# A change to a kernel

A Trainium2 kernel in raw Bass. Each change is traced through the code before it is run; then its result is given, and at the end why.

## The inputs

From the reference program:

~~~python
kernel_name = 'mk_flamingo_gated_d1_seqx_r2_4f3292'
~~~

The reference program's inputs, by name, type and shape:

~~~text
x: float32 [4, 1024, 1024]
ctx_2048: float32 [4, 1024, 1024]
g_xattn: float32 [1]
g_ffn: float32 [1]
L0_xattn_w: float32 [1024]
L0_xattn_u: float32 [1024]
L0_ffn_W0: float32 [4096, 1024]
L0_ffn_bias0: float32 [4096]
L0_ffn_W1: float32 [1024, 4096]
L0_ffn_bias1: float32 [1024]
~~~

## The kernel

This version passes the check below. Parts that the changes do not touch are left out, as marked.

~~~python
from contextlib import ExitStack
import numpy as np
import concourse.bass as bass
from concourse import mybir
ALU = mybir.AluOpType
ACT = mybir.ActivationFunctionType
F32 = mybir.dt.float32
F16 = mybir.dt.float16
P = 128
B, L, H, N = 4, 1024, 1024, 4096
CB = H // P
TILES = L // P
HALF = 512
HT = HALF // P
UNITS = 2 * CB
NB = N // P
Q = 4
# ... lines 18 to 21 left out
BANKS = 3
RING1, RING2 = 5, 3
EPS = 1e-5
W_SCALE = 1024.0
U_MAX = 88.0
SEED = 1e-30
QUARTER = HALF // 2
FIRST = 3 * CB
LAST = FIRST + (B - 1) * UNITS
def chunk(n):
    ch, c = divmod(n, CB)
    if ch < 2:
        return 0, 0, QUARTER * ch, QUARTER, c
    return (ch - 1) // 2, (ch - 1) % 2, 0, HALF, c
LAG = 25
# ... lines 37 to 44 left out
MEAN_SLOT = {}
VAR_AFTER, DEV_AFTER, SCALE_AFTER = 6, 8, 11
# ... lines 47 to 55 stand in the diff
        UNIT_SLOT[FIRST + i] = at + k
    for i in range(HT):
# ... lines 58 to 64 left out
        at, n, T = EXTRA + SLOTS * b, FIRST + UNITS * b, TILES * (b + 1)
# ... lines 66 to 81 left out
MEAN_AT = {k: half for half, k in MEAN_SLOT.items()}
VAR_AT = {k + VAR_AFTER: half for half, k in MEAN_SLOT.items()}
# ... lines 84 to 93 stand in the diff
STORE_POS = {g: i for i, g in enumerate(STORE_ORDER)}
STORE_POS.update({g: g for g in range(NB, 2 * NB)})
STORE_AT = {3 + 19 * i // 10: g for i, g in enumerate(STORE_ORDER)}
# ... lines 97 to 100 left out
def ring_slot(g):
    if g < NB:
        return g % RING1, g // RING1
    slot = (g - NB) % RING2
    return slot, (g - NB) // RING2 + len(range(slot, NB, RING1))
def build(nc, x, xT, vT, consts, wrow, w0, w1, out):
    x2_dram = nc.dram_tensor("x2_dram", (B, CB, P, 2, HALF), F32).ap()
    x2_view = x2_dram.rearrange("b (h c) p u t -> b c u p h t", h=2)
    norms_dram = nc.dram_tensor("norms_dram", (2 * B, HT, P, 2), F32).ap()
    var_dram = nc.dram_tensor("var_dram", (2 * B, 2, HALF), F32).ap()
    parts_dram = nc.dram_tensor("parts_dram", (2 * STEPS, P, 2 * Q * 1024), F16).ap()
    with ExitStack() as ctx:
        def sb(name, shape, dt=F32):
            return ctx.enter_context(nc.sbuf_tensor(name, shape, dt))
        def ps(name, shape, dt=F32):
            return ctx.enter_context(nc.psum_tensor(name, shape, dt))
        def sem(name):
            return ctx.enter_context(nc.semaphore(name))
        def sems(name, n=2):
            return [sem(f"{name}{i}") for i in range(n)]
        share = sb("share", [P, P])
        ident, ident16 = sb("ident", [P, P]), sb("ident16", [P, P], F16)
        small = sb("small", [P, 2 + 3 * CB + NB + B * CB])
        gates, w_, u_ = small[:, 0:2], small[:, 2:2 + CB], small[:, 2 + CB:2 + 2 * CB]
# ... lines 125 to 144 stand in the diff
        seeds, state = sb("seeds", [P, B, CB, 2]), sb("state", [P, CB, 2])
        X2 = sb("X2", [P, UNITS, HALF])
        XT = sb("XT", [P, CB, L], F16)
        DT = sb("DT", [P, NB, L], F16)
        stage = sb("stage", [P, RING2, 1024])
# ... lines 150 to 155 stand in the diff
        acc = [accs[:, i, :] for i in range(BANKS)]
        front = [ps(f"front{i}", [P, 2, HALF]) for i in range(2)]
        back = ps("back", [P, CB, P], F16)
        s_const, s_wrow = sem("s_const"), sem("s_wrow")
        s_pool0, s_dve0, s_act0 = (sem(f"s_{n}") for n in ("pool0", "dve0", "act0"))
        x_landed, v4_landed, v_landed = sems("x_landed", HT), sems("v4_landed", 4), sems("v_landed")
        xT_landed = sems("xT_landed", 8)
# ... lines 163 to 170 stand in the diff
        seeded, ev_done, q_done, p_done, den_done, num_done, rec_done, saved = (
            sem(n) for n in ("seeded", "ev_done", "q_done", "p_done", "den_done", "num_done", "rec_done", "saved"))
        x2t_done, xt_done, xt_copied = sem("x2t_done"), sem("xt_done"), sem("xt_copied")
        sum_done, mean_done, centred, squared, added, var_done, dev_ready, dev_done, scaled = (
            sem(n) for n in ("sum_done", "mean_done", "centred", "squared", "added", "var_done", "dev_ready",
                             "dev_done", "scaled"))
        var_stored, var_landed, dev_stored, dev_landed = (
            sem(n) for n in ("var_stored", "var_landed", "dev_stored", "dev_landed"))
        hi_done, ws_done, lo_done = sem("hi_done"), sem("ws_done"), sem("lo_done")
        mm_done, acc_drained, out_added = sem("mm_done"), sem("acc_drained"), sem("out_added")
        block = ctx.enter_context(nc.Block())
        def unit_banks(n):
            if n >= 2 * CB:
                pair = front[n % 2]
# ... lines 185 to 194 stand in the diff
            i = g if g < LAG else 8 + g - LAG
            if i < 4:
# ... lines 197 to 217 left out
        def _(sp):
            def load_x(T):
                half, slot = T // HT, T % HT if T < TILES else T % 2
                if HT <= T < TILES + 2:
                    sp.wait_ge(kt_done, CB * (1 if T < HT + 2 else 2 if T < TILES else 3))
                if T >= TILES + 2:
                    sp.wait_ge(bn_done[0], 2 * (T - 1))
                sp.dma_start(xin[:, slot, :], x[T]).then_inc(x_landed[slot], 16)
            def store_norms(T):
                sp.wait_ge(rstd_done[0], T + 1)
                sp.dma_start(norms_dram[T // HT, T % HT], mv[:, 0, T % 2, :]).then_inc(norms_stored[T % 2], 16)
            def load_norms(half):
# ... lines 230 to 233 left out
                else:
                    sp.wait_ge(kt_done, FIRST)
                row = norms_dram[half:half + 1].rearrange("o a p k -> o (a p k)")
                sp.dma_start(xin[:, 2 + half % 2, :], row.to_broadcast([P, 2 * HALF])).then_inc(norms_landed[half % 2], 16)
            def load_v(n):
                b, h, off, w, c = chunk(n)
                if n < 2 * CB:
                    if n >= 4:
                        sp.wait_ge(ev_done, n - 3)
                    sp.dma_start(V4[:, n % 4, :], vT[b, c][:, off:off + w]).then_inc(v4_landed[n % 4], 16)
                else:
                    sp.wait_ge(ev_done, max(n - 1, 2 * CB))
                    sp.dma_start(V[:, n % 2, :], vT[b, CB * h + c]).then_inc(v_landed[n % 2], 16)
            def load_xT(n):
                b, h, off, w, c = chunk(n)
# ... lines 249 to 261 left out
            def store_x2(n):
                b, h, _, _, c = chunk(n)
                i = CB * h + c
                sp.wait_ge(x2_done, n + 1)
                sp.dma_start(x2_dram[b, i // 2], X2[:, i - 1:i + 1, :]).then_inc(x2_stored[b % 2], 16)
            def load_piece(g):
                slot, n = ring_slot(g)
                if n:
                    sp.wait_ge(lo_done, NB if g < NB + RING2 and g >= NB else g - (RING1 if g < NB else RING2) + 1)
                src = w0[g] if g < NB else w1[g - NB]
                sp.dma_start(ring[slot], src).then_inc(wst_landed[slot], 16)
# ... lines 273 to 293 left out
            def store_out(b, s):
# ... lines 295 to 301 stand in the diff
            for g in range(RING1):
                load_piece(g)
            for n in range(2, 4):
                load_v(n)
# ... lines 306 to 317 left out
            for g in BEHIND:
                load_piece(g + RING1)
# ... lines 320 to 327 stand in the diff
                        if k == NB - Q + 1:
# ... lines 329 to 349 left out
                        load_xT(14 + K)
# ... lines 351 to 369 stand in the diff
                        if T + 2 < TILES * B:
                            load_x(T + 2)
                    if K - 3 in LN1_AT and LN1_AT[K - 3] >= TILES and LN1_AT[K - 3] % HT == HT - 1:
                        load_norms(LN1_AT[K - 3] // HT)
                    if K - 1 in VAR_AT:
                        half = VAR_AT[K - 1]
                        sp.wait_ge(dev_ready, half - 1)
                        sp.dma_start(var_dram[half, 0:1], total[0:1, half % 2, :]).then_inc(var_stored, 16)
# ... lines 378 to 413 left out
            for slot in range(2):
                sp.wait_ge(out_stored[slot], 16 * HT * B)
        @block.gpsimd
        def _(pool):
# ... lines 418 to 424 stand in the diff
            nc.gpsimd.affine_select(out=ident[:, :], in_=ident[:, :], compare_op=ALU.not_equal, fill=1.0,
# ... lines 426 to 434 stand in the diff
                    pool.wait_ge(saved, CB * (b + n // CB - 1 if b == 0 else b + 1) + c + 1)
                nc.gpsimd.tensor_copy(S[:, n % 2, :, 0], state[:, c, :] if h or off else seeds[:, b, c, :])\
                    .then_inc(seeded, 1)
            def rstd_of(i, T):
                pool.wait_ge(ve_done[i], T + 1)
                to = mv[:, 0, T % 2, 1:2] if i == 0 and T >= TILES else rstd[:, i, T % 2, 1:2]
# ... lines 441 to 449 stand in the diff
                if n >= FIRST and c:
                    pool.wait_ge(x2_done, n + 1)
                    if c == 1 and half >= 4:
                        pool.wait_ge(scaled, CB * (half - 3))
                    if c > 1:
                        pool.wait_ge(sum_done, (CB - 1) * (half - 2) + c - 1)
                    nc.gpsimd.tensor_tensor(total[:, half % 2, :], X2[:, CB * h + c - 1, :] if c == 1 else
                                            total[:, half % 2, :], slot, ALU.add).then_inc(sum_done, 1)
                if h == 0:
                    if n >= CB:
                        pool.wait_ge(seeded, n + 1 if b == 0 else n - CB + 1)
                    nc.gpsimd.tensor_copy(state[:, c, :], S[:, n % 2, :, w]).then_inc(saved, 1)
                if n + 2 < LAST:
# ... lines 463 to 471 stand in the diff
                if half > 2:
                    pool.wait_ge(dev_stored, 16 * (half - 2))
                nc.gpsimd.tensor_tensor(tokens[:, 1, :], tokens[:, 0, :], power[:, :].to_broadcast([P, HT]), ALU.pow)\
                    .then_inc(dev_done, 1)
            for n in range(2):
                seed(n)
# ... lines 478 to 487 stand in the diff
            rstd_of(0, 3)
            for g in BEHIND:
                lo_piece(g)
            for b in range(B):
                for k in range(0 if b else -EXTRA, SLOTS):
# ... lines 493 to 501 left out
                            rstd_of(1, T)
# ... lines 503 to 509 stand in the diff
                        residual(n)
# ... lines 511 to 514 left out
                    if b == 0 and GROUPS1 - Q <= k < GROUPS1:
                        lo_piece(NB + k - GROUPS1 + Q)
                    if b == 0 and GROUPS1 <= k < SLOTS - 2 * Q and k % (2 * Q) < Q:
                        lo_piece(NB + Q * ((k - GROUPS1) // (2 * Q) + 1) + k % Q)
# ... lines 519 to 535 stand in the diff
                    act.wait_ge(kt_done, n + 1)
                else:
                    act.wait_ge(k_ready, n - FIRST + 1)
                if n == 0:
                    act.wait_ge(s_dve0, 6)
                lack = 1 if b and h else 0
                bank = unit_banks(n)[0]
# ... lines 543 to 554 stand in the diff
                    act.wait_ge(added, CB * (half - 2) + c - 1)
                nc.scalar.activation(front[1][:, c % 2, :], X2[:, CB * (half % 2) + c, :], ACT.Square)\
# ... lines 557 to 560 left out
            def hi_piece(g):
                s = g // Q
                slot, n = ring_slot(g)
                act.wait_ge(wst_landed[slot], 16 * (n + 1))
                if LAG <= g < NB:
                    act.wait_ge(mm_done, AT[1, g - LAG + 8] + 1)
                    stored(act, g - LAG + 8)
                elif s >= STEPS:
                    v = s - STEPS
                    act.wait_ge(mm_done, EXTRA + (GROUPS1 - Q * (2 - v) + Q if v < 2 else GROUPS1 + 2 * (v - 1)))
                    if v >= 2:
                        stored(act, g - 2 * Q)
# ... lines 573 to 580 stand in the diff
                if quarter and nb in (8, 16, 24):
                    stored(act, {8: 6, 16: 7, 24: 24}[nb])
                nc.scalar.activation(DT[:, nb, QUARTER * quarter:QUARTER * (quarter + 1)],
                                     acc[m % BANKS][:, 0:QUARTER], ACT.Gelu,
                                     bias=b0[:, nb:nb + 1], scale=1.0 / W_SCALE).then_inc(acc_drained, 1)
            def gelu(b, k):
# ... lines 587 to 589 left out
                nc.scalar.activation(DT[:, nb, HALF * half:HALF * (half + 1)], acc[m % BANKS], ACT.Gelu,
                                     bias=b0[:, nb:nb + 1], scale=1.0 / W_SCALE).then_inc(acc_drained, 1)
            def round_e(b, g):
# ... lines 593 to 595 left out
                    act.wait_ge(out_added, 2 * CB * b + g - 1)
# ... lines 597 to 613 stand in the diff
                    K = EXTRA + SLOTS * b + k
                    if (b, k) in ((0, NB), (1, 0)):
                        for slot in range(8):
                            act.wait_ge(w_stored[slot], 32 * (NB // 8) * (b + 1))
                    if b == 0 and NB <= k < 2 * NB - Q and k % Q == 0:
                        load_parts((k - NB) // Q + 1, EXTRA + k)
                    if b and k % (2 * Q) == 0 and not (b == B - 1 and k == SLOTS - 2 * Q):
                        load_parts((k // (2 * Q) + 1) % (2 * STEPS),
                                   EXTRA + GROUPS * b if k == 0 else group_of(b, k - 1) + 1)
# ... lines 623 to 630 stand in the diff
                    if K in CENTRE_AT:
# ... lines 632 to 642 left out
                    if b == 0 and GROUPS1 - Q - 1 <= k < GROUPS1 - 1:
                        hi_piece(NB + k - GROUPS1 + Q + 1)
                    if b == 0 and GROUPS1 - 1 <= k < SLOTS - 2 * Q - 1 and (k + 1) % (2 * Q) < Q:
# ... lines 646 to 656 stand in the diff
                    nc.vector.bn_stats(stats[:, i, h, :], halves[h]).then_inc(bn_done[i], 1)
                dve.wait_ge(bn_done[i], 2 * T + 2)
                nc.vector.bn_aggr(mv[:, i, T % 2, :], stats[:, i, :, :].rearrange("p h k -> p (h k)"))\
                    .then_inc(mv_done[i], 1)
                dve.wait_ge(mv_done[i], T + 1)
                nc.vector.tensor_scalar(rstd[:, i, T % 2, 0:1], mv[:, i, T % 2, 1:2], EPS, None, ALU.add)\
                    .then_inc(ve_done[i], 1)
# ... lines 664 to 693 stand in the diff
                    dve.wait_ge(xt_done, T - 1)
                nc.vector.tensor_scalar(xhs[T % 2], token_banks(T).rearrange("p h c -> p (h c)"),
                                        mv[:, 1, T % 2, 0:1], rstd[:, 1, T % 2, 1:2],
                                        ALU.subtract, ALU.mult).then_inc(xh_ready, 1)
            def keys(n):
                b, h, _, _, c = chunk(n)
                half, i = 2 * b + h, CB * h + c
                E = unit_banks(n)[0]
# ... lines 702 to 708 stand in the diff
                else:
                    dve.wait_ge(y_done, n - 1)
# ... lines 711 to 713 left out
                nc.vector.tensor_tensor(E, X2[:, i, :], m, ALU.subtract).then_inc(kc_done, 1)
                dve.wait_ge(kc_done, at)
                nc.vector.tensor_tensor(E, E, r, ALU.mult).then_inc(ks_done, 1)
                dve.wait_ge(ks_done, at)
                nc.vector.scalar_tensor_tensor(E, ramp, wp[:, c:c + 1], E, ALU.mult, ALU.add).then_inc(k_ready, 1)
            def unit(n):
                j, w, c = n % 2, chunk(n)[3], n % CB
                E, EV = unit_banks(n)
                S_p, S_q = S[:, j, 0, :], S[:, j, 1, :]
                if n < 2 * CB:
                    values = V4[:, n % 4, :]
                    dve.wait_ge(v4_landed[n % 4], 16 * (n // 4 + 1))
                else:
# ... lines 727 to 733 stand in the diff
                dve.wait_ge(ev_done, n + 1)
                nc.vector.tensor_tensor_scan(S_p[:, 1:w + 1], decay[:, c:c + 1].to_broadcast([P, w]), EV,
                                             S_p[:, 0:1], ALU.mult, ALU.add).then_inc(p_done, 1)
                dve.wait_ge(q_done, n + 1)
# ... lines 738 to 751 stand in the diff
                if c == 0:
                    dve.wait_ge(mean_done, half - 1)
                    dve.wait_ge(x2_stored[b % 2], 16 * CB * (b // 2 + 1))
                nc.vector.tensor_tensor(slot, slot, front[0][:, 0, :], ALU.subtract).then_inc(centred, 1)
            def add_square(half, c):
                dve.wait_ge(squared, CB * (half - 2) + c + 1)
                if c == 0:
                    if half > 2:
                        dve.wait_ge(var_done, half - 2)
                    nc.vector.tensor_copy(squares, front[1][:, 0, :]).then_inc(added, 1)
                else:
                    dve.wait_ge(added, CB * (half - 2) + c)
                    nc.vector.tensor_tensor(squares, squares, front[1][:, c % 2, :], ALU.add).then_inc(added, 1)
# ... lines 765 to 768 left out
            def scale(half, c):
# ... lines 770 to 773 left out
                nc.vector.tensor_tensor(XT[:, c, HALF * h:HALF * (h + 1)], X2[:, CB * h + c, :],
                                        total[:, h, :], ALU.mult).then_inc(scaled, 1)
# ... lines 776 to 782 left out
            dve.wait_ge(s_pool0, 7)
            stats_x(0)
            dve.wait_ge(s_const, 16)
            nc.vector.tensor_scalar(wp[:, :], w_, 0.0, None, ALU.max).then_inc(s_dve0, 1)
            nc.vector.tensor_scalar(wn[:, :], w_, 0.0, None, ALU.min).then_inc(s_dve0, 1)
            dve.wait_ge(s_dve0, 2)
            nc.vector.tensor_tensor(uu[:, :], u_, wp[:, :], ALU.add).then_inc(s_dve0, 1)
            dve.wait_ge(s_dve0, 3)
            nc.vector.tensor_scalar(uu[:, :], uu[:, :], U_MAX, None, ALU.min).then_inc(s_dve0, 1)
            dve.wait_ge(s_dve0, 4)
            nc.vector.tensor_scalar(shift[:, 0, :], uu[:, :], 0.0, -0.5, ALU.max, ALU.mult).then_inc(s_dve0, 1)
# ... lines 794 to 817 stand in the diff
                    if K == SECOND:
                        stats_x(4)
# ... lines 820 to 834 stand in the diff
                            if T < 7:
                                stats_x2(T + 1)
                            norm_x2(T)
# ... lines 838 to 858 left out
                        add_out(b - 1, 2 * CB - 1)
# ... lines 860 to 885 stand in the diff
            def tokens_x2(T):
# ... lines 887 to 902 stand in the diff
                pe.wait_ge(y_done, FIRST + UNITS * (half // 2))
# ... lines 904 to 911 left out
            def group_early(m):
# ... lines 913 to 916 left out
                for c in range(CB):
                    for part in range(2):
                        mm = nc.tensor.matmul(acc[m % BANKS][:, 0:QUARTER], piece_block(nb, part, c),
                                              XT[:, c, QUARTER * quarter:QUARTER * (quarter + 1)],
                                              start=(c == 0 and part == 0), stop=(c == CB - 1 and part == 1))
                mm.then_inc(mm_done, 1)
            def group1(b, k):
# ... lines 924 to 934 left out
                for c in range(CB):
                    for part in range(2):
                        mm = nc.tensor.matmul(acc[m % BANKS], W[:, (nb // Q) % 2, part, nb % Q, P * c:P * (c + 1)],
                                              XT[:, c, HALF * half:HALF * (half + 1)],
                                              start=(c == 0 and part == 0), stop=(c == CB - 1 and part == 1))
                mm.then_inc(mm_done, 1)
            def quarter2(b, k):
# ... lines 942 to 952 left out
                for c in range(CB):
                    nb = CB * q + c
                    for part in range(2):
                        mm = nc.tensor.matmul(acc[m % BANKS], W[:, s % 2, part, q, P * c:P * (c + 1)],
                                              DT[:, nb, HALF * half:HALF * (half + 1)],
# ... lines 958 to 970 stand in the diff
                c = n - 2
                pe.wait_ge(x2_done, c + 1)
                for T in range(2):
# ... lines 974 to 979 stand in the diff
                for k in range(0 if b else -EXTRA, SLOTS):
# ... lines 981 to 984 left out
                    if K == SECOND:
                        tokens_x2(2)
# ... lines 987 to 992 stand in the diff
                            if T < 7:
# ... lines 994 to 1001 left out
                    if K in (0, SECOND, THIRD):
                        pe.wait_ge(xt_copied, {0: 2, SECOND: HT, THIRD: TILES}[K])
# ... lines 1004 to 1009 left out
def kernel(x, ctx_2048, g_xattn, g_ffn, L0_xattn_w, L0_xattn_u, L0_ffn_W0, L0_ffn_bias0, L0_ffn_W1,
# ... lines 1011 to 1017 left out
    arrays = {
# ... lines 1019 to 1021 left out
        "consts": np.concatenate([
            np.broadcast_to(np.asarray(g_xattn).reshape(1, 1), (P, 1)),
# ... lines 1024 to 1030 stand in the diff
    arrays = {n: np.ascontiguousarray(a) for n, a in arrays.items()}
    nc = bacc.Bacc("TRN2", target_bir_lowering=False, num_devices=1)
# ... lines 1033 to 1038 left out
~~~

## The check

Each version is built for the chip and then run in the instruction-level simulator with its race detector on. The run must end, and the outputs must be finite and agree with the reference within bounds. A version can fail by a data race, a semaphore race, a deadlock, NaN or inf, wrong values, a read of memory that it has not written, or a refusal by the build. The simulator fills memory that was never written with NaN and refuses most reads of bytes that still belong to an earlier tile. The race detector takes semaphore waits and drains, with what follows from them, as order. Queue order serves between TensorE's matmuls and transposes, except in the row-tile case below; on another engine it does not order a compute instruction's write after an earlier compute instruction's read, whatever the distance. It also counts as data races, when nothing orders them, two engines on one PSUM bank and 32-partition quadrant, reads included; two matmuls from different row tiles of one tiling mode into one bank and quadrant; and two Pool instructions in which different Q7 cores both read or both write the same 16 partitions, the cores being counted from each operand's start partition. A wait on an engine's compute instruction covers its earlier compute instructions. Most reads of SBUF or PSUM bytes last written under another tensor's name are refused, padding included.

## Change 1, to the kernel above

~~~diff
--- before.py
+++ after.py
@@ -47,9 +47,9 @@
 KEY_SLOT = {}
 SECOND, THIRD = LAG, len(EARLY)
 def place_front():
-    for i, (k, a) in enumerate(((1, 5), (1, 8), (3, 10), (3, 13), (8, 16), (8, 19), (13, 21), (13, 24))):
+    for i, (k, a) in enumerate(((0, 4), (0, 7), (1, 9), (1, 12), (7, 14), (7, 17), (12, 19), (12, 22))):
         UNIT_SLOT[CB + i], ADD_SLOT[CB + i] = k, a
-    for i, (k, a) in enumerate(((31, 36), (32, 41), (37, 46), (42, 50), (47, 55), (51, 60), (56, 63), (61, 63))):
+    for i, (k, a) in enumerate(((28, 33), (29, 37), (34, 42), (38, 46), (43, 51), (47, 55), (52, 60), (56, 63))):
         UNIT_SLOT[2 * CB + i], ADD_SLOT[2 * CB + i] = k, a
     at = EXTRA
     for i, k in enumerate((43, 46, 49, 52, 56, 59, 62, 66, 69, 72, 76, 79, 82, 85, 89, 92)):
@@ -84,10 +84,11 @@
 DEV_AT = {k + DEV_AFTER: half for half, k in MEAN_SLOT.items()}
 CENTRE_AT = {k + 1 + i: (half, i) for half, k in MEAN_SLOT.items() for i in range(CB // 2)}
 SCALE_AT = {k + SCALE_AFTER + i: (half, i) for half, k in MEAN_SLOT.items() for i in range(CB // 2)}
-WITH_UNIT = ((0, 1), (2,), (3, 4), (5,), (6, 7), (8,), (9, 10), (11,))
-BEHIND = (12, 13, 14)
-PREP_SLOT = {15 + j: 1 + 2 * j for j in range(LAG - 15)}
-PREP_SLOT.update({LAG + j: 34 + 3 * j for j in range(NB - LAG)})
+WITH_UNIT = ((0,), (1,), (2,), (3, 4), (5,), (6,), (7,), (8,))
+BEHIND = (9, 10, 11)
+PREP_SLOT = {12 + j: 2 * j - j // 6 for j in range(LAG - 12)}
+PREP_SLOT.update({g: s for g, s in zip(range(LAG, NB), (33, 35, 37, 40, 43, 46, 49))})
+BY_POOL = (14, 17, 20, 23) + tuple(range(LAG, NB))
 PREP_AT = {k: g for g, k in PREP_SLOT.items()}
 STORE_ORDER = (0, 1, 2, 3, 6, 8, 9, 7, 10, 11, 12, 13, 14, 4, 5, 24, 16, 17, 18, 19, 20, 21, 22, 23, 15, 25, 26,
                27, 28, 29, 30, 31)
@@ -125,20 +126,23 @@
         b0, b1 = small[:, 2 + 2 * CB:2 + 2 * CB + NB], small[:, 2 + 2 * CB + NB:2 + 3 * CB + NB]
         v0 = small[:, 2 + 3 * CB + NB:].rearrange("p (b c) -> p b c", b=B)
         tg = sb("tg", [P, 2])
-        power, negt = sb("power", [P, 1]), sb("negt", [P, TILES])
+        power = sb("power", [P, 1])
         wn, decay = sb("wn", [P, CB]), sb("decay", [P, CB])
         wp, uu, bonus, shift = sb("wp", [P, CB]), sb("uu", [P, CB]), sb("bonus", [P, CB]), sb("shift", [P, 2, CB])
         grow = sb("grow", [P, H])
+        ones_w = grow[0:2, :]
         xin = sb("xin", [P, HT, H])
         norms = [xin[:, 2 + i, :].rearrange("p (t k) -> p t k", k=2) for i in range(2)]
         ramp = grow[:, 0:HALF]
         stats, mv, rstd = sb("stats", [P, 2, 2, 6]), sb("mv", [P, 2, 2, 2]), sb("rstd", [P, 2, 2, 2])
-        offset = sb("offset", [P, HT])
+        offset = sb("offset", [P, TILES])
         xh = sb("xh", [P, H], F16)
         total = sb("total", [P, 2, HALF])
         squares = xh[:, :].bitcast(F32)
         xhs = [xh[:, :], total[:, 0, :].bitcast(F16)]
         tokens = sb("tokens", [P, 2, HT])
+        lift = total[0:2, 1, :]
+        offset2 = sb("offset2", [P, 1])
         V = sb("V", [P, 2, HALF])
         V4 = V[:, :, :].rearrange("p k (i t) -> p (k i) t", i=2)
         S = sb("S", [P, 2, 2, HALF + 1])
@@ -150,6 +154,7 @@
         W = sb("W", [P, 2, 2, Q, 1024], F16)
         e16 = sb("e16", [P, 2, HALF], F16)
         xo = sb("xo", [P, 2, L])
+        diag = e16[:, :, :].rearrange("p h t -> p (h t)").bitcast(F32).rearrange("p (i t) -> p i t", i=HT)
         X2h = X2[:, :, :].bitcast(F16)
         ring = [stage[:, i, :] for i in range(RING2)] + [xo[:, i, :] for i in range(2)]
         accs = ps("accs", [P, BANKS, HALF])
@@ -163,8 +168,9 @@
         x2_stored, xo_landed, out_stored = sems("x2_stored"), sems("xo_landed"), sems("out_stored")
         wst_landed, w_landed, w_stored = sems("wst_landed", RING1), sems("w_landed"), sems("w_stored", 8)
         bn_done, mv_done, ve_done, rstd_done = (sems(n) for n in ("bn_done", "mv_done", "ve_done", "rstd_done"))
-        offset_done, xn_done, xn_ready, xh_ready = (
-            sem(n) for n in ("offset_done", "xn_done", "xn_ready", "xh_ready"))
+        offset_done, diag_done, row_done, lifted, xh_ready, offset2_done = (
+            sem(n) for n in ("offset_done", "diag_done", "row_done", "lifted", "xh_ready", "offset2_done"))
+        yq_done, xh1_ready = sem("yq_done"), sem("xh1_ready")
         norms_stored, norms_landed, ramp_ready = sems("norms_stored"), sems("norms_landed"), sem("ramp_ready")
         kc_done, ks_done, k_ready = sem("kc_done"), sem("ks_done"), sem("k_ready")
         kt_done, e_ready, y_done, x2_done = (sem(n) for n in ("kt_done", "e_ready", "y_done", "x2_done"))
@@ -185,10 +191,18 @@
                 return pair[:, 0, :], pair[:, 1, :]
             bank = front[n % 4 // 2 if n >= CB else 0][:, n % 2, :]
             return bank[:, 0:QUARTER], bank[:, QUARTER:]
+        def row_bank(ch):
+            if ch == 0:
+                return back[0:1, :, :].rearrange("p c t -> p (c t)").bitcast(F32)[:, 0:QUARTER]
+            return front[0][0:1, 0, 0:(QUARTER if ch == 1 else HALF)]
+        def lift_of(ch):
+            return lift[:, QUARTER * ch:QUARTER * (ch + 1)] if ch < 2 else lift
         def token_banks(T):
             if T == 0:
                 return accs[:, 0:2, :]
             return front[(1, 0, 1)[T - 1] if T < HT else T % 2][:, :, :]
+        def channel_bank(T):
+            return acc[2].bitcast(F16).rearrange("p (c t) -> p c t", c=CB) if T == 1 else back[:, :, :]
         def piece(g, part):
             if g >= NB:
                 return W[:, (g // Q) % 2, part, g % Q:g % Q + 1, :]
@@ -295,7 +309,6 @@
                 sp.wait_ge(out_added, 2 * CB * b + 2 * (s + 1))
                 sp.dma_start(out[b, s], xo[:, s % 2, :]).then_inc(out_stored[s % 2], 16)
             load_x(0)
-            sp.dma_start(grow[:, :], wrow).then_inc(s_wrow, 16)
             load_x(1)
             for n in range(2):
                 load_v(n)
@@ -320,8 +333,8 @@
             for b in range(B):
                 for k in range(0 if b else -EXTRA, SLOTS):
                     K = EXTRA + SLOTS * b + k
-                    if K - 1 in PREP_AT and PREP_AT[K - 1] + RING1 < NB:
-                        load_piece(PREP_AT[K - 1] + RING1)
+                    if K - 3 in PREP_AT and PREP_AT[K - 3] + RING1 < NB:
+                        load_piece(PREP_AT[K - 3] + RING1)
                     if K in STORE_AT:
                         store_piece(STORE_AT[K])
                     if b == 0:
@@ -351,19 +364,19 @@
                     if K == 2:
                         load_x(HT)
                         load_x(HT + 1)
-                    if K in (4, 7, 10, 12):
-                        load_v({4: 12, 7: 13, 10: 14, 12: 15}[K])
+                    if K in (3, 5, 8, 10):
+                        load_v({3: 12, 5: 13, 8: 14, 10: 15}[K])
                     if K in (12, 17, 22, 26):
                         store_x2({12: 9, 17: 11, 22: 13, 26: 15}[K])
                     if K == 15:
                         load_x(HT + 2)
                         load_x(HT + 3)
-                    if K in (23, 24):
-                        load_v(K - 23 + 2 * CB)
+                    if K in (20, 21):
+                        load_v(K - 20 + 2 * CB)
                     if 27 <= K < 27 + CB:
                         load_xT(K - 27 + 2 * CB)
-                    if K in (45, 54, 63, 67):
-                        store_x2({45: 17, 54: 19, 63: 21, 67: 23}[K])
+                    if K in (41, 50, 59, 66):
+                        store_x2({41: 17, 50: 19, 59: 21, 66: 23}[K])
                     if K - 1 in LN1_AT and LN1_AT[K - 1] >= TILES:
                         T = LN1_AT[K - 1]
                         store_norms(T)
@@ -418,7 +431,7 @@
             nc.gpsimd.memset(ident[:, :], 0.0).then_inc(s_pool0, 1)
             nc.gpsimd.memset(power[:, :], -0.5).then_inc(s_pool0, 1)
             nc.gpsimd.memset(share[:, :], 1.0 / H).then_inc(s_pool0, 1)
-            nc.gpsimd.iota(negt[:, :], [[-P, TILES]], base=0, channel_multiplier=-1,
+            nc.gpsimd.iota(lift, [[-1, HALF]], base=0, channel_multiplier=0,
                            allow_small_or_imprecise_dtypes=True).then_inc(s_pool0, 1)
             nc.gpsimd.memset(seeds[:, :, :, :], SEED).then_inc(s_pool0, 1)
             pool.wait_ge(s_pool0, 5)
@@ -426,9 +439,18 @@
                                     base=0, pattern=[[-1, P]], channel_multiplier=1).then_inc(s_pool0, 1)
             pool.wait_ge(s_pool0, 6)
             nc.gpsimd.tensor_copy(ident16[:, :], ident[:, :]).then_inc(s_pool0, 1)
+            nc.gpsimd.memset(grow[0:1, :], 1.0).then_inc(s_pool0, 1)
+            pool.wait_ge(s_wrow, 16)
+            pool.wait_ge(s_pool0, 8)
+            nc.gpsimd.tensor_scalar(ones_w, ones_w, 0.0, None, ALU.max).then_inc(s_pool0, 1)
             pool.wait_ge(s_const, 16)
             nc.gpsimd.tensor_tensor(seeds[:, :, :, 0], seeds[:, :, :, 1], v0, ALU.mult).then_inc(s_pool0, 1)
-            pool.wait_ge(s_pool0, 8)
+            pool.wait_ge(s_pool0, 10)
+            pool.wait_ge(s_act0, 1)
+            nc.gpsimd.tensor_tensor(seeds[:, :, :, 0], seeds[:, :, :, 0],
+                                    tg[:, 0:1].to_broadcast([P, B * CB]).rearrange("p (b c) -> p b c", b=B),
+                                    ALU.mult).then_inc(s_pool0, 1)
+            pool.wait_ge(s_pool0, 11)
             def seed(n):
                 b, h, off, _, c = chunk(n)
                 if h or off:
@@ -441,9 +463,14 @@
                 nc.gpsimd.tensor_tensor(to, rstd[:, i, T % 2, 0:1], power[:, :], ALU.pow)\
                     .then_inc(rstd_done[i], 1)
             def residual(n):
+                b, h, off, w, c = chunk(n)
                 pool.wait_ge(y_done, n + 1)
+                if b == 0:
+                    y = S[:, n % 2, 1, 0:w]
+                    pool.wait_ge(num_done, n + 1)
+                    nc.gpsimd.tensor_tensor(y, S[:, n % 2, 0, 0:w], y, ALU.mult).then_inc(yq_done, 1)
+                    pool.wait_ge(yq_done, n + 1)
                 pool.wait_ge(xT_landed[n % 8], 16 * (n // 8 + 1))
-                b, h, off, w, c = chunk(n)
                 slot = X2[:, CB * h + c, off:off + w]
                 nc.gpsimd.tensor_tensor(slot, slot, S[:, n % 2, 1, 0:w], ALU.add).then_inc(x2_done, 1)
                 half = 2 * b + h
@@ -463,9 +490,12 @@
                     pool.wait_ge(x2_done, n + 1)
                     seed(n + 2)
             def lo_piece(g):
-                pool.wait_ge(ws_done, g + 1)
                 hi, lo = piece(g, 0), piece(g, 1)
                 staged = ring[ring_slot(g)[0]].rearrange("p (k n) -> p k n", k=hi.shape[1])
+                if g in BY_POOL:
+                    pool.wait_ge(hi_done, g + 1)
+                    nc.gpsimd.tensor_scalar(staged, staged, W_SCALE, None, ALU.mult).then_inc(ws_done, 1)
+                pool.wait_ge(ws_done, g + 1)
                 nc.gpsimd.tensor_tensor(lo, staged, hi, ALU.subtract).then_inc(lo_done, 1)
             def deviation(half):
                 pool.wait_ge(var_landed, 16 * (half - 1))
@@ -478,10 +508,12 @@
             for T in range(2):
                 rstd_of(0, T)
             for n in range(CB):
-                lo_piece(WITH_UNIT[n][0])
-                residual(n)
                 for g in WITH_UNIT[n][1:]:
                     lo_piece(g)
+                if n < CB - 1:
+                    lo_piece(WITH_UNIT[n][0])
+                residual(n)
+            lo_piece(WITH_UNIT[CB - 1][0])
             rstd_of(0, 2)
             rstd_of(1, 0)
             rstd_of(1, 1)
@@ -503,7 +535,7 @@
                     if K + 1 in LN1_AT:
                         rstd_of(0, LN1_AT[K + 1])
                     if K == LN1_SLOT[TILES]:
-                        pool.wait_ge(xn_ready, TILES)
+                        pool.wait_ge(kt_done, FIRST)
                         nc.gpsimd.iota(ramp, [[-1, HALF]], base=0, channel_multiplier=0,
                                        allow_small_or_imprecise_dtypes=True).then_inc(ramp_ready, 1)
                     for n in ADDS_AT.get(K, ()):
@@ -519,17 +551,32 @@
         @block.scalar
         def _(act):
             act.dma_start(small[:, :], consts).then_inc(s_const, 16)
+            act.dma_start(grow[1:2, :], wrow).then_inc(s_wrow, 16)
             act.wait_ge(s_const, 16)
             act.wait_ge(s_dve0, 2)
             nc.scalar.activation(tg[:, :], gates, ACT.Tanh).then_inc(s_act0, 1)
             nc.scalar.activation(decay[:, :], wn[:, :], ACT.Exp).then_inc(s_act0, 1)
             act.wait_ge(s_dve0, 4)
             nc.scalar.activation(bonus[:, :], uu[:, :], ACT.Exp).then_inc(s_act0, 1)
-            def norm_x(T):
-                act.wait_ge(offset_done, T + 1)
-                row = xin[:, T, :]
-                nc.scalar.activation(row, row, ACT.Identity, bias=offset[:, T:T + 1],
-                                     scale=rstd[:, 0, T % 2, 1:2]).then_inc(xn_done, 1)
+            def diag_x(T):
+                act.wait_ge(rstd_done[0], T + 1)
+                if T == 0:
+                    act.wait_ge(s_pool0, 7)
+                if T >= HT:
+                    act.wait_ge(kt_done, CB if T < HT + 2 else 2 * CB)
+                nc.scalar.activation(diag[:, T % HT, :], ident[:, :], ACT.Copy, scale=rstd[:, 0, T % 2, 1:2])\
+                    .then_inc(diag_done, 1)
+            def lift_row(ch):
+                act.wait_ge(row_done, (2, 4, TILES)[ch])
+                if ch == 2:
+                    act.wait_ge(kt_done, 2 * CB)
+                if ch == 0:
+                    act.wait_ge(s_pool0, 4)
+                nc.scalar.activation(lift_of(ch)[0:1, :], row_bank(ch), ACT.Copy).then_inc(lifted, 1)
+            def norm_x2(T):
+                act.wait_ge(offset2_done, 1)
+                nc.scalar.activation(xhs[T % 2], token_banks(T).rearrange("p h c -> p (h c)"), ACT.Identity,
+                                     bias=offset2[:, :], scale=rstd[:, 1, T % 2, 1:2]).then_inc(xh1_ready, 1)
             def exps(n):
                 b, h, _, _, c = chunk(n)
                 if b == 0:
@@ -543,12 +590,10 @@
                 nc.scalar.activation(bank, bank, ACT.Exp, bias=shift[:, lack, c:c + 1]).then_inc(e_ready, 1)
             def copy_xt(T):
                 act.wait_ge(xt_done, T + 1)
-                tile = T
                 if T == HT:
                     stored(act, 4)
                     stored(act, 5)
-                nc.scalar.activation(XT[:, :, P * tile:P * (tile + 1)], back[:, :, :], ACT.Copy)\
-                    .then_inc(xt_copied, 1)
+                nc.scalar.activation(XT[:, :, P * T:P * (T + 1)], channel_bank(T), ACT.Copy).then_inc(xt_copied, 1)
             def square(half, c):
                 act.wait_ge(centred, CB * (half - 2) + c + 1)
                 if half > 2 or c >= 2:
@@ -573,8 +618,10 @@
                 hi = piece(g, 0)
                 staged = ring[slot].rearrange("p (k n) -> p k n", k=hi.shape[1])
                 nc.scalar.activation(hi, staged, ACT.Copy, scale=W_SCALE).then_inc(hi_done, 1)
-                act.wait_ge(hi_done, g + 1)
-                nc.scalar.activation(ring[slot], ring[slot], ACT.Copy, scale=W_SCALE).then_inc(ws_done, 1)
+                if g not in BY_POOL:
+                    act.wait_ge(hi_done, g + 1)
+                    act.wait_ge(ws_done, g)
+                    nc.scalar.activation(ring[slot], ring[slot], ACT.Copy, scale=W_SCALE).then_inc(ws_done, 1)
             def gelu_early(m):
                 quarter, nb = EARLY[m]
                 act.wait_ge(mm_done, m + 1)
@@ -597,17 +644,19 @@
                 nc.scalar.activation(e16[:, g % 2, :], acc[m % BANKS], ACT.Identity,
                                      bias=b1[:, g // 2:g // 2 + 1], scale=1.0 / W_SCALE).then_inc(acc_drained, 1)
             for T in range(2):
-                norm_x(T)
+                diag_x(T)
+            lift_row(0)
             for n in range(CB):
                 exps(n)
                 for g in WITH_UNIT[n]:
                     hi_piece(g)
-            hi_piece(BEHIND[0])
-            norm_x(2)
+            diag_x(2)
+            norm_x2(1)
+            diag_x(3)
             copy_xt(0)
             copy_xt(1)
-            norm_x(3)
-            for g in BEHIND[1:]:
+            lift_row(1)
+            for g in BEHIND:
                 hi_piece(g)
             for b in range(B):
                 for k in range(0 if b else -EXTRA, SLOTS):
@@ -623,8 +672,12 @@
                     for n in UNITS_AT.get(K, ()):
                         exps(n)
                     if K == SECOND:
+                        diag_x(4)
                         copy_xt(2)
                         copy_xt(3)
+                        for T in range(5, 8):
+                            diag_x(T)
+                        lift_row(2)
                     if K == THIRD:
                         for T in range(HT, TILES):
                             copy_xt(T)
@@ -646,11 +699,15 @@
                         hi_piece(NB + Q * ((k + 1 - GROUPS1) // (2 * Q) + 1) + (k + 1) % Q)
         @block.vector
         def _(dve):
-            def stats_of(i, T, halves, free):
+            def stats_of(i, T, halves):
                 if i == 0 and T >= TILES + 2:
                     dve.wait_ge(norms_stored[T % 2], 16 * ((T - TILES) // 2))
+                elif i == 0 and T >= 2:
+                    dve.wait_ge(offset_done, T - 1)
+                    dve.wait_ge(diag_done, T - 1)
                 elif T >= 2:
-                    dve.wait_ge(free, T - 1)
+                    dve.wait_ge(xh_ready, T - 2)
+                    dve.wait_ge(xh1_ready, 1)
                 if T >= 1:
                     dve.wait_ge(mv_done[i], T)
                 for h in range(2):
@@ -664,30 +721,19 @@
             def stats_x(T):
                 slot = T % HT if T < TILES else T % 2
                 dve.wait_ge(x_landed[slot], 16 * (T // HT + 1) if T < TILES else 16 * ((T - TILES) // 2 + 3))
-                stats_of(0, T, [xin[:, slot, 0:HALF], xin[:, slot, HALF:H]], xn_done)
+                stats_of(0, T, [xin[:, slot, 0:HALF], xin[:, slot, HALF:H]])
             def offset_x(T):
                 dve.wait_ge(rstd_done[0], T + 1)
                 nc.vector.tensor_scalar(offset[:, T:T + 1], mv[:, 0, T % 2, 0:1], rstd[:, 0, T % 2, 1:2], -1.0,
                                         ALU.mult, ALU.mult).then_inc(offset_done, 1)
-            def norm_x(T):
-                dve.wait_ge(rstd_done[0], T + 1)
-                row = xin[:, T % HT, :]
-                nc.vector.tensor_scalar(row, row, mv[:, 0, T % 2, 0:1], rstd[:, 0, T % 2, 1:2],
-                                        ALU.subtract, ALU.mult).then_inc(xn_done, 1)
-            def lessen_x(T):
-                row = xin[:, T % HT, :]
-                dve.wait_ge(xn_done, T + 1)
-                if T == 0:
-                    dve.wait_ge(s_pool0, 7)
-                    dve.wait_ge(s_wrow, 16)
-                    nc.vector.tensor_scalar(grow[:, :], grow[:, :], 0.0, None, ALU.max).then_inc(s_dve0, 1)
-                    dve.wait_ge(s_dve0, 7)
-                nc.vector.scalar_tensor_tensor(row, grow[:, :], negt[:, T % TILES:T % TILES + 1], row,
-                                               ALU.mult, ALU.add).then_inc(xn_ready, 1)
+            def offset_x2(T):
+                dve.wait_ge(rstd_done[1], T + 1)
+                nc.vector.tensor_scalar(offset2[:, :], mv[:, 1, T % 2, 0:1], rstd[:, 1, T % 2, 1:2], -1.0,
+                                        ALU.mult, ALU.mult).then_inc(offset2_done, 1)
             def stats_x2(T):
                 dve.wait_ge(x2t_done, T + 1)
                 rows = token_banks(T)
-                stats_of(1, T, [rows[:, 0, :], rows[:, 1, :]], xh_ready)
+                stats_of(1, T, [rows[:, 0, :], rows[:, 1, :]])
             def norm_x2(T):
                 dve.wait_ge(rstd_done[1], T + 1)
                 if T >= 2:
@@ -702,7 +748,7 @@
                 m, r = norms[half % 2][:, :, 0], norms[half % 2][:, :, 1]
                 if i == 0:
                     if b == 1:
-                        dve.wait_ge(xh_ready, TILES)
+                        dve.wait_ge(xh_ready, TILES - 1)
                     else:
                         dve.wait_ge(dev_ready, 2 * (b - 1))
                     dve.wait_ge(ramp_ready, 1)
@@ -727,7 +773,7 @@
                     values = V[:, j, :]
                     dve.wait_ge(v_landed[j], 16 * ((n - 2 * CB) // 2 + 1))
                 dve.wait_ge(e_ready, n + 1)
-                nc.vector.tensor_tensor(EV, E, values, ALU.mult).then_inc(ev_done, 1)
+                nc.vector.scalar_tensor_tensor(EV, E, tg[:, 0:1], values, ALU.mult, ALU.mult).then_inc(ev_done, 1)
                 dve.wait_ge(seeded, n + 1)
                 nc.vector.tensor_tensor_scan(S_q[:, 1:w + 1], decay[:, c:c + 1].to_broadcast([P, w]), E,
                                              S_q[:, 0:1], ALU.mult, ALU.add).then_inc(q_done, 1)
@@ -738,14 +784,17 @@
                 nc.vector.scalar_tensor_tensor(E, E, bonus[:, c:c + 1], S_q[:, 0:w], ALU.mult, ALU.add)\
                     .then_inc(den_done, 1)
                 dve.wait_ge(p_done, n + 1)
-                nc.vector.scalar_tensor_tensor(EV, EV, bonus[:, c:c + 1], S_p[:, 0:w], ALU.mult, ALU.add)\
+                num = S_p[:, 0:w] if n < FIRST else EV
+                nc.vector.scalar_tensor_tensor(num, EV, bonus[:, c:c + 1], S_p[:, 0:w], ALU.mult, ALU.add)\
                     .then_inc(num_done, 1)
                 dve.wait_ge(den_done, n + 1)
+                if n < FIRST:
+                    nc.vector.reciprocal(S_q[:, 0:w], E).then_inc(y_done, 1)
+                    return
                 nc.vector.reciprocal(S_q[:, 0:w], E).then_inc(rec_done, 1)
                 dve.wait_ge(num_done, n + 1)
-                dve.wait_ge(rec_done, n + 1)
-                nc.vector.scalar_tensor_tensor(S_q[:, 0:w], EV, tg[:, 0:1], S_q[:, 0:w],
-                                               ALU.mult, ALU.mult).then_inc(y_done, 1)
+                dve.wait_ge(rec_done, n - FIRST + 1)
+                nc.vector.tensor_tensor(S_q[:, 0:w], EV, S_q[:, 0:w], ALU.mult).then_inc(y_done, 1)
             def centre(half, c):
                 b = half // 2
                 slot = X2[:, CB * (half % 2) + c, :]
@@ -794,24 +843,20 @@
             dve.wait_ge(s_dve0, 5)
             nc.vector.scalar_tensor_tensor(shift[:, 1, :], wp[:, :], float(-HALF), shift[:, 0, :],
                                            ALU.mult, ALU.add).then_inc(s_dve0, 1)
+            stats_x(1)
             offset_x(0)
-            stats_x(1)
-            lessen_x(0)
             offset_x(1)
-            lessen_x(1)
             dve.wait_ge(s_act0, 3)
             for n in range(CB):
                 unit(n)
             stats_x(2)
             stats_x2(0)
-            offset_x(2)
             stats_x2(1)
             norm_x2(0)
+            offset_x2(1)
+            offset_x(2)
             stats_x(3)
-            norm_x2(1)
-            lessen_x(2)
             offset_x(3)
-            lessen_x(3)
             for b in range(B):
                 for k in range(0 if b else -EXTRA, SLOTS):
                     K = EXTRA + SLOTS * b + k
@@ -820,15 +865,13 @@
                         stats_x2(2)
                         stats_x2(3)
                         norm_x2(2)
-                        norm_x(4)
+                        offset_x(4)
                         stats_x(5)
                         norm_x2(3)
-                        lessen_x(4)
                         for T in range(5, 8):
-                            norm_x(T)
+                            offset_x(T)
                             if T < 7:
                                 stats_x(T + 1)
-                            lessen_x(T)
                     if K == THIRD:
                         stats_x2(4)
                         for T in range(4, 8):
@@ -860,26 +903,41 @@
             add_out(B - 1, 2 * CB - 1)
         @block.tensor
         def _(pe):
-            def transpose_piece(n, T):
-                c, j = n % CB, T % 2 if n < 2 * CB else T % HT
+            def key_row(n):
+                ch, c = divmod(n, CB)
+                nc.tensor.matmul(unit_banks(n)[0], ones_w[:, P * c:P * (c + 1)], lift_of(ch), start=True, stop=False)
+            def key_pieces(n):
+                ch, c = divmod(n, CB)
                 bank = unit_banks(n)[0]
-                return nc.tensor.transpose(bank[:, P * j:P * (j + 1)], xin[:, T % HT, P * c:P * (c + 1)], ident[:, :])
+                tiles = ((0, 1), (2, 3), range(HT, TILES))[ch]
+                for j, T in enumerate(tiles):
+                    mm = nc.tensor.matmul(bank[:, P * j:P * (j + 1)], xin[:, T % HT, P * c:P * (c + 1)],
+                                          diag[:, T % HT, :], start=False, stop=(T == tiles[-1]))
+                mm.then_inc(kt_done, 1)
+            def row_x(T):
+                pe.wait_ge(offset_done, T + 1)
+                if T >= HT:
+                    pe.wait_ge(xh_ready, 2)
+                ch = min(T // 2, 2)
+                j = T % 2 if ch < 2 else T % HT
+                nc.tensor.matmul(row_bank(ch)[:, P * j:P * (j + 1)], offset[:, T:T + 1], ident[:, :],
+                                 start=True, stop=True).then_inc(row_done, 1)
             def unit(n):
                 ch, c = divmod(n, CB)
                 tiles = ((0, 1), (2, 3), range(HT, TILES))[ch]
                 if c == 0:
-                    pe.wait_ge(xn_ready, tiles[-1] + 1)
+                    pe.wait_ge(diag_done, tiles[-1] + 1)
+                    pe.wait_ge(lifted, ch + 1)
                 if ch == 1 and c in (2, 3):
-                    pe.wait_ge(xh_ready, 2)
+                    pe.wait_ge(xh1_ready, 1)
                 elif ch == 1 and c >= 4:
                     pe.wait_ge(y_done, n - 3)
                 elif ch == 2 and c < 2:
-                    pe.wait_ge(xh_ready, 3 + c)
+                    pe.wait_ge(xh_ready, 2 + c)
                 else:
                     pe.wait_ge(y_done, n - 1)
-                for T in tiles:
-                    mm = transpose_piece(n, T)
-                mm.then_inc(kt_done, 1)
+                key_row(n)
+                key_pieces(n)
             def token_piece(T, c):
                 return nc.tensor.transpose(token_banks(T)[:, c // HT, P * (c % HT):P * (c % HT + 1)],
                                            X2[:, CB * (T // HT) + c, P * (T % HT):P * (T % HT + 1)], ident[:, :])
@@ -887,16 +945,19 @@
                 ready = (2 if T < HT else 3) * CB
                 pe.wait_ge(x2_done, ready)
                 pe.wait_ge(y_done, ready)
-                pe.wait_ge(xh_ready, T - 1)
+                pe.wait_ge(xh_ready, T - 2)
                 for c in range(CB):
                     mm = token_piece(T, c)
                 mm.then_inc(x2t_done, 1)
             def channels_x2(T):
-                pe.wait_ge(xh_ready, T + 1)
-                if T:
+                if T == 1:
+                    pe.wait_ge(xh1_ready, 1)
+                else:
+                    pe.wait_ge(xh_ready, max(T, 1))
+                if T > 1:
                     pe.wait_ge(xt_copied, T)
                 for c in range(CB):
-                    mm = nc.tensor.transpose(back[:, c, :], xhs[T % 2][:, P * c:P * (c + 1)], ident16[:, :])
+                    mm = nc.tensor.transpose(channel_bank(T)[:, c, :], xhs[T % 2][:, P * c:P * (c + 1)], ident16[:, :])
                 mm.then_inc(xt_done, 1)
             def means(half):
                 pe.wait_ge(sum_done, (CB - 1) * (half - 1))
@@ -958,13 +1019,15 @@
                                               start=(nb == 0 and part == 0), stop=(nb == NB - 1 and part == 1))
                 if q == Q - 1:
                     mm.then_inc(mm_done, 1)
-            pe.wait_ge(s_pool0, 7)
+            pe.wait_ge(s_pool0, 9)
             for T in range(2):
-                pe.wait_ge(xn_ready, T + 1)
-                for n in range(2):
-                    mm = transpose_piece(n, T)
-                    if T == 1:
-                        mm.then_inc(kt_done, 1)
+                row_x(T)
+            pe.wait_ge(lifted, 1)
+            for n in range(2):
+                key_row(n)
+            pe.wait_ge(diag_done, 2)
+            for n in range(2):
+                key_pieces(n)
             for n in range(2, CB + 2):
                 if n < CB:
                     unit(n)
@@ -974,6 +1037,8 @@
                     mm = token_piece(T, c)
                     if c == CB - 1:
                         mm.then_inc(x2t_done, 1)
+            for T in range(2):
+                row_x(2 + T)
             for T in range(2):
                 channels_x2(T)
             for b in range(B):
@@ -987,6 +1052,8 @@
                         tokens_x2(3)
                         channels_x2(2)
                         channels_x2(3)
+                        for T in range(HT, TILES):
+                            row_x(T)
                     if K == THIRD:
                         tokens_x2(4)
                         for T in range(4, 8):
@@ -1024,7 +1091,7 @@
             np.broadcast_to(np.asarray(g_ffn).reshape(1, 1), (P, 1)),
             blocks(L0_xattn_w, CB), blocks(L0_xattn_u, CB), blocks(L0_ffn_bias0, NB), blocks(L0_ffn_bias1, CB),
             np.asarray(ctx_2048)[:, 0, :].reshape(B * CB, P).T], axis=1),
-        "wrow": np.broadcast_to(np.asarray(L0_xattn_w).reshape(1, H), (P, H)),
+        "wrow": np.asarray(L0_xattn_w).reshape(1, H),
         "w0": np.asarray(L0_ffn_W0).reshape(NB, P, CB, P).transpose(0, 3, 2, 1).reshape(NB, P, 1024),
         "w1": np.asarray(L0_ffn_W1).reshape(CB, P, Q, CB, P).transpose(0, 2, 4, 3, 1).reshape(NB, P, 1024),
     }
~~~

### Trace

1. The diff, hunk by hunk.
- Slot tables for units and pieces are retimed, and `BY_POOL` is new.
- `negt` goes. `ones_w` (grow rows 0:2), `lift` (total rows 0:2, slot 1), `offset2` and `diag` (over e16) are new.
- New semaphores: `diag_done`, `row_done`, `lifted`, `offset2_done`, `yq_done`, `xh1_ready`.
- `row_bank` and `channel_bank` name PSUM views, and `lift_of` names slices of `lift`.
- SP drops the grow load, and ACT loads `grow[1:2]`. SP load slots move.
- Pool: iota into `lift`, ones row, seeds times tanh gate, numerator product in `residual`, scaling in `lo_piece`, a new order of `lo_piece` and `residual`, and a new ramp wait.
- ACT: `diag_x`, `lift_row`, `norm_x2(1)`.
- DVE: `norm_x` and `lessen_x` go, `offset_x2` comes, `unit` ends early for n < FIRST.
- PE: keys become matmuls `key_row` plus `key_pieces`, and `row_x` is new.
- Host: `wrow` is [1, H].

2. Pool start-up counts. `s_pool0`: ident 1, power 2, share 3, lift iota 4, seeds 5, affine 6, ident16 7, ones row 8, max over two rows 9, v0 product 10, gate product 11. PE waits 9, which covers ident and `ones_w`. `lift_row(0)` waits 4, which covers the iota before row 0 is replaced. The max over rows 0:2 waits `s_wrow` 16 and count 8, so both rows are written. This closes.

3. Diag storage. e16 is 2 x 512 fp16, which is 512 fp32, or four 128-wide slices. `diag_x(4)` rewrites slice 0 after `kt_done` >= 8, when units 0 to 7 have read it. `diag_x(6)` rewrites slice 2 after 16. The first FFN use of e16 follows much later gelu and matmul work. Closed.

4. rstd and mv parity. T=2 overwrites T=0's slots. `stats_of` waits `offset_done` >= 1 and `diag_done` >= 1, so both readers are finished. For T=5 it needs `diag_done` 4, and ACT issues `diag_x(3)` before SECOND. For T=6 it needs 5: ACT reaches `diag_x(5)` after `copy_xt(3)`, which needs `xh_ready` 2 and `xh1_ready`, and channel 3 needs `xh_ready` 3; DVE issues `norm_x2(3)` before `stats_x(6)`. No cycle.

5. `xh_ready` recount. DVE now counts T=0 as 1, T=2 as 2, T=3 as 3, through T=7 as 7. `keys` waits TILES - 1 = 7, and `row_x` for T >= 4 waits 2, meaning `token_banks(2)` = front[0] is free before the row matmul writes it. `lift_row(2)` waits row_done 8 and `kt_done` 16, so the chunk 1 matmuls have finished with `lift`. Closed.

6. `ws_done` now has two incrementing engines. ACT waits `ws_done` >= g before its own scaling, and Pool waits `hi_done` >= g + 1 for its pieces. For g = 14 Pool raises it to 15, and ACT for g = 15 waits 15. The increments are chained in piece order, so the count names a piece. Closed.

7. Pool's order at start-up. `WITH_UNIT[3]` is (3, 4). The loop over `[1:]` runs first, so `lo_piece(4)` is issued before `lo_piece(3)`. `lo_done` can be 4 with pieces 0, 1, 2, 4 finished. `load_piece(8)` uses ring slot 3 and waits `lo_done` >= 8 - 5 + 1 = 4. Does the DMA overwrite slot 3 under `lo_piece(3)`? That wait alone does not cover it. SP's calls between `load_v(3)` and the BEHIND loop are left out, and an earlier wait there could cover it (`ev_done` 6 needs the seed issued after `residual(3)`, which follows `lo_piece(3)`). The race is possible and stays undecided on the printed lines.

8. Key mathematics, chunk 0. `key_row` adds ones times the offset row plus max(w,0) times row 1 of `lift`; `key_pieces` adds x times diag(rstd). Bank start=True comes once in `key_row`, then start=False accumulates over columns it has written. The Trainium skill on PSUM says a first matmul clears the bits over the bank and later ones add where bits are set. Two 256-column halves share a bank, but EV is written by DVE, not by a matmul. The sum is x*rstd - mean*rstd - t*wp for t = 0..255. Correct.

9. Chunk 1. `lift_of(1)` is columns 256..511, whose row 1 holds -256..-511. The tokens are 256..511. Correct.

10. Chunk 2 (n = 16..23). `chunk(16)` gives b = 0, h = 1, w = 512, tokens 512..1023. `lift_of(2)` is all of `lift`. Who writes row 1? Only `iota(lift, [[-1, HALF]], base=0, channel_multiplier=0)`, giving 0..-511. `lift_row(2)` writes `lift_of(ch)[0:1, :]`, row 0 only. The removed form used `negt` with TILES columns stepping -P, so tile 4 started at -512 and tile 7 ended at -1023. The new ramp is therefore 512 short for each token of this half.

11. Does another term supply -512*wp? `shift[:, 1, :]` is `wp * float(-HALF)` plus `shift[:, 0, :]`, exactly that term. `exps` picks it with `lack = 1 if b and h else 0`, a line the diff leaves alone. For n = 16, b = 0, so lack = 0. Batches 1 to 3 have a 0..-511 ramp with lack = 1, which confirms that the second half needs the extra term. `offset` is per token and cannot carry a per-channel amount, and `seed` passes `state` on unscaled. Nothing else closes it.

12. Effect. For a channel with w > 0, every key of tokens 512..1023 of batch 0 is too large by 512*w in the exponent, so E and EV in that half are exp(512*w) too heavy against the carried state and its seed. Numerator and denominator stay finite at modest keys, but the weighted mean shifts from old tokens to new ones. For w <= 0, wp is 0 and nothing changes. The code's split of w into `wp` and `wn` handles positive values; the input distribution is not printed.

13. Gate move. EV is E*tg*v, and the v0 seeds also carry tg, so the numerator is scaled throughout. The later `y` has no gate. For n < FIRST, `num` goes to S_p after the scan; the in-place read S_p[0:w] is element-aligned, and column w, which `state` copies, stays. Correct.

14. Weighing. The missing -512*wp is deterministic on every schedule wherever w is positive, and it shows as finite wrong outputs in batch 0's second half. The ring slot 3 overlap would be met earlier, but it hangs on left-out SP waits. The forecast is wrong values, with a data race as the main alternative.

Verdict before the run: it gives wrong values (chance of passing: 13 in 100).

### Result

The version failed with a data race.

~~~text
RaceCondition: Single-core race (core 0)
WRITE(xo) without proper synchronization with prior op READ(xo) which is Pool instruction #37, but this WRITE is only synchronized with Pool instructions through #36. The current op is SDMA packets on HWDGE queue of SP (qSPDynamicHW) engines 0,1,2,3,4,5,6,7,8,9,10,11,12,13,14,15 (#29 on engine 0).
Prior Instruction I-1302 :  PL TensorTensor wait:S[ws_done]>=4 out=[dt.float16@X2_set+15360:[[16384, 128], [1, 1024]]] in=[dt.float32@xo_set:[[2048, 128], [1, 1024]], dt.float16@X2_set+14336:[[16384, 128], [1, 1024]]] op=AluOpType.subtract  update:S[lo_done]++1
Current Instruction I-90 :  SP DMACopy wait:S[lo_done]>=4 out=[dt.float32@xo_set:[[2048, 128], [1, 1024]]] in=[dt.float32@w0_in_set+1048576:[[1024, 128], [1, 1024]]] queue=qSPDynamicHW mode=Copy oob_is_err=True cce_op=AluOpType.bypass single_packet=False ant_dge_precooked=True  update:S[wst_landed3]+=16
~~~

## Trying a fix

Step 7 found it: the DMA waiting `lo_done`>=4 is `load_piece(8)` (w0 offset 8 x 131072) writing xo; Pool #37, waiting `ws_done`>=4, is `lo_piece(3)`, and #36 `lo_piece(4)`. Pieces must finish in order. Steps 10 and 11's missing 512*wp is mended too.

~~~diff
--- before.py
+++ after.py
@@ -509,8 +509,7 @@
                 rstd_of(0, T)
             for n in range(CB):
-                for g in WITH_UNIT[n][1:]:
-                    lo_piece(g)
                 if n < CB - 1:
-                    lo_piece(WITH_UNIT[n][0])
+                    for g in WITH_UNIT[n]:
+                        lo_piece(g)
                 residual(n)
             lo_piece(WITH_UNIT[CB - 1][0])
@@ -586,5 +585,5 @@
                 if n == 0:
                     act.wait_ge(s_dve0, 6)
-                lack = 1 if b and h else 0
+                lack = 1 if h else 0
                 bank = unit_banks(n)[0]
                 nc.scalar.activation(bank, bank, ACT.Exp, bias=shift[:, lack, c:c + 1]).then_inc(e_ready, 1)
~~~

Pool now issues pieces 0 to 8 in ascending order, so `lo_done` 4 includes `lo_piece(3)`; both pieces still precede `residual(3)`, so no new wait cycle arises. `lack` 1 for units 16 to 23 supplies -512*wp, and `s_dve0` 6 already covers `shift[:, 1, :]`. No buffer or count is added. The remaining risk is a later race or a wrong value that the early stop hid, likely around the retimed slots. Chance of passing: 66 in 100.

The patched version passed the check.

The run confirms that the patched version passes with both hunks in; it was not run on a chip. The reorder cures the race: it adds no wait and gives up only issuing piece 4 before piece 3, while `lo_piece(8)` stays behind `residual(7)`. The `lack` hunk is right by the code, but no run tested it alone, so it is not proven. The printed lines show no other place to mend.

## Why change 1 failed

The deciding rule is about counts: a wait for at least a count covers a piece only when the count cannot be reached without that piece's increment. Before the change Pool issued the pieces in ascending order, and the same wait in `load_piece` protected the slot.

The second fault has its own rule: a bias that depends on the half must match the ramp that the keys were built with. The old keys of batch 0 carried the full token number through `negt`, so `lack` 0 was right for them. The new ramp restarts at each half, as it does in batches 1 to 3.

A chip would be exposed to the race too: the semaphore is the only order between the DMA and Pool, so piece 8 can land in bytes Pool is still reading. Not run.

The trace in hindsight. Step 7 found the very pair, with the right count, then left it "undecided on the printed lines", and step 14 ranked it below wrong values. It assumed that some other wait might cover what the slot's own wait no longer did.

The cover it offered is also miscounted. `ev_done` 6 does not need the seed issued after `residual(3)`. That seed is `seed(5)`, and `unit(5)` raises `ev_done` to 6 before its `dve.wait_ge(seeded, n + 1)`. Only `ev_done` 7, from the next unit, follows it. The printed `unit` shows this. Whether an earlier SP wait reaches that far rests on left-out lines, and the race message shows that none does. The slot's own wait in `load_piece` was the protection to judge, and it no longer covered `lo_piece(3)`.

The second fault, in steps 10 to 12, holds on the code. The patched version does not have it, since it sets `lack` to 1 in every second half. No run shows that fault alone.

Step 4 has a slip that changes nothing. The `diag_done` 5 that `stats_x(6)` needs comes from `diag_x(4)`, which ACT issues before `copy_xt(2)`; `diag_x(5)`, after `copy_xt(3)`, gives the 6 that `stats_x(7)` needs. DVE issues `norm_x2(3)` before both, so there is still no cycle.

To carry over. When a change reorders the increments of a counting semaphore, list which items make up each count and compare that with the item that the waiting instruction depends on, here the piece whose buffer the DMA overwrites. If the count no longer includes it, treat the wait as lost unless another wait is traced to that item instruction by instruction.
